# A change to a kernel

A Trainium2 kernel in Tile for eight cores. Each change is traced through the code before it is run; then its result is given, and at the end why.

## The inputs

From the reference program:

~~~python
kernel_name = 'mk_seq_preln_d1_jaxref_r4_847eed'
~~~

The reference program's inputs, by name, type and shape, before any split over the cores:

~~~text
L0_attn_hidden_states: bfloat16 [4, 1024, 512]
L0_attn_attn_norm_w: bfloat16 [512]
L0_attn_q_w: bfloat16 [512, 512]
L0_attn_k_w: bfloat16 [512, 512]
L0_attn_v_w: bfloat16 [512, 1024]
L0_attn_g_w: bfloat16 [512, 1024]
L0_attn_o_w: bfloat16 [1024, 512]
L0_attn_gnorm_w: bfloat16 [128]
L0_attn_mlp_norm_w: bfloat16 [512]
L0_attn_gate_w: bfloat16 [512, 2816]
L0_attn_down_w: bfloat16 [1408, 512]
L0_ffn_w_gate: bfloat16 [512, 2048]
L0_ffn_w_up: bfloat16 [512, 2048]
L0_ffn_w_down: bfloat16 [2048, 512]
~~~

## The kernel

This version passes the check below.

~~~python
import ml_dtypes
import numpy as np
from concourse import mybir
from concourse.libnrt import (
    PhysicalAddress,
    get_dma_mask_from_physical,
    logical_to_physical_core_id,
)
F = mybir.ActivationFunctionType
A = mybir.AluOpType
BF = mybir.dt.bfloat16
F32 = mybir.dt.float32
U16 = mybir.dt.uint16
POOL, SP = mybir.EngineType.Pool, mybir.EngineType.SP
MANUAL = {mybir.EngineType.PE, mybir.EngineType.DVE, mybir.EngineType.Activation}
ORDERED = MANUAL | {POOL}
GROUP = [list(range(8))]
bf16 = ml_dtypes.bfloat16
D, H, DK, DV, T, INTER, FF = 512, 8, 64, 128, 512, 1408, 2048
def input_shard_spec():
    return {"L0_attn_hidden_states": (("core_a", "core_b"), "hbm", None)}
def _peer(arm, r):
    ph = logical_to_physical_core_id(
        arm.logical - arm.logical % 8 + r, arm.node_id_4, trn_type="TRN2"
    )
    return PhysicalAddress.from_phys(ph), get_dma_mask_from_physical(arm.pa.phys, ph)
def _inbound(arm, r):
    ph = logical_to_physical_core_id(
        arm.logical - arm.logical % 8 + r, arm.node_id_4, trn_type="TRN2"
    )
    return bin(get_dma_mask_from_physical(ph, arm.pa.phys)).count("1")
def _tables():
    gamma = 1.0 - 2.0 ** (-5.0 - np.arange(H))
    inv = 1.0 / 10000.0 ** (np.arange(0, DK, 2) / DK)
    p = np.arange(128)
    t = np.arange(T)
    ang = t[None, :] * inv[p % 32][:, None]
    cos = np.cos(ang)
    sgn = np.where(p % 64 < 32, -1.0, 1.0)
    sin = np.sin(ang) * sgn[:, None]
    rq = np.stack([cos, sin], 1) * DK**-0.5
    rk = np.zeros((128, 4, 2, T))
    for ft in range(4):
        g = gamma[2 * ft + p // 64][:, None] ** (-t[None, :].astype(np.float64))
        rk[:, ft, 0] = cos * g
        rk[:, ft, 1] = sin * g
    perm = np.zeros((128, 128))
    perm[p, p ^ 32] = 1.0
    caus = (p[None, :] >= p[:, None]).astype(np.float64)
    rot = np.zeros((128, 4, 128))
    a512 = 512.0 * inv
    for pr in range(4):
        for hh in range(2):
            g5 = gamma[2 * pr + hh] ** 512.0
            for i in range(32):
                c, s = np.cos(a512[i]) * g5, np.sin(a512[i]) * g5
                b = hh * 64
                rot[b + i, pr, b + i] = c
                rot[b + 32 + i, pr, b + i] = s
                rot[b + 32 + i, pr, b + 32 + i] = c
                rot[b + i, pr, b + 32 + i] = -s
    ii = (np.arange(4)[None, :] * 128 + p[:, None]).astype(np.float64)
    eps = 1e-6 * gamma[None, None, :] ** (-2.0 * ii[:, :, None])
    mats = np.concatenate(
        [np.eye(128), perm, caus, rot.reshape(128, 512)], 1
    ).astype(bf16)
    return (
        rq.reshape(128, 1024).astype(bf16),
        rk.reshape(128, 4096).astype(bf16),
        mats,
        eps.reshape(128, 32).astype(np.float32),
    )
def kernel(tc, ins, outs):
    nc = tc.nc
    g = {k[3:]: v for k, v in ins.items()}
    x_in, out = g["attn_hidden_states"], outs[0]
    rq_np, rk_np, mats_np, eps_np = _tables()
    rq_d = nc.inline_tensor(rq_np, name="rope_q")
    rk_d = nc.inline_tensor(rk_np, name="rope_k")
    mats_d = nc.inline_tensor(mats_np, name="mats")
    eps_d = nc.inline_tensor(eps_np, name="epst")
    def load(dst, src):
        nc.sync.dma_start(out=dst, in_=src)
    def wview(name):
        return g[name].rearrange("(k p) n -> p k n", p=128)
    with (
        tc.sbuf_pool(name="keep", bufs=1) as kp,
        tc.psum_pool(name="ps", bufs=8) as pp,
    ):
        def psum(dt=F32):
            return pp.tile([128, 512 if dt == F32 else 1024], dt, name="ps", tag="ps")
        warm = kp.tile([128, T], BF, name="warm")
        nc.vector.memset(warm[:], 0.0)
        x = kp.tile([128, 4, D], BF, name="x")
        xs = x_in[0].rearrange("(t p) d -> p t d", p=128)
        mats = kp.tile([128, 896], BF, name="mats_s")
        ident, perm, caus = mats[:, 0:128], mats[:, 128:256], mats[:, 256:384]
        rot = mats[:, 384:896].rearrange("p (a b) -> p a b", a=4)
        nwa = kp.tile([4, 128], BF, name="nwa")
        nwb = kp.tile([5, 128], BF, name="nwb")
        load(x[:, 0], xs[:, 0])
        load(x[:, 1], xs[:, 1])
        load(mats[:, 0:256], mats_d[:, 0:256])
        load(nwa[:], g["attn_attn_norm_w"].rearrange("(a p) -> a p", p=128))
        epst = kp.tile([128, 4, 8], F32, name="epst_s")
        mhalf = kp.tile([128, 16], F32, name="mhalf")
        nc.vector.memset(mhalf[:], -0.5)
        xp = kp.tile([128, 4, D], F32, name="xp")
        r = kp.tile([128, 4, D], F32, name="r")
        hmT = kp.tile([128, 4, T], BF, name="hmT")
        act = kp.tile([128, 11, T], BF, name="act")
        gate_w = kp.tile([128, 4, 2 * INTER], BF, name="gate_w")
        down_w = kp.tile([128, 11, D], BF, name="down_w")
        wn = kp.tile([128, 16], F32, name="wn")
        V = nc.vector
        ts4 = [slice(t * 128, t * 128 + 128) for t in range(4)]
        def transpose4(dst_ps, src):
            for kt in range(src.shape[-1] // 128):
                nc.tensor.transpose(dst_ps[:, ts(kt)], src[:, ts(kt)], ident)
        def rsqrt(dst, src, eps):
            nc.gpsimd.tensor_scalar(dst, src, eps, None, A.add)
            nc.gpsimd.tensor_tensor(dst, dst, mhalf[:, 0 : dst.shape[-1]], A.pow)
        def ts(i):
            return slice(i * 128, i * 128 + 128)
        def quad(ap_):
            return ap_.rearrange("p (a b) -> p a b", a=4)
        def mlp(ft, lo, hi):
            pg, pu = psum(), psum()
            n = hi - lo
            for dst, off in ((pg, 0), (pu, INTER)):
                for kt in range(4):
                    nc.tensor.matmul(
                        dst[:, 0:n], lhsT=gate_w[:, kt, off + ft * 128 : off + ft * 128 + 128],
                        rhs=hmT[:, kt, lo:hi], start=(kt == 0), stop=(kt == 3),
                    )
            sg = kp.tile([128, T], BF, name="sg", bufs=3)
            nc.scalar.activation(sg[:, 0:n], pg[:, 0:n], F.Silu)
            V.tensor_tensor(act[:, ft, lo:hi], pu[:, 0:n], sg[:, 0:n], A.mult)
        with (
            tc.sbuf_pool(name="attn", bufs=1) as ap,
            tc.manual_schedule(engines=ORDERED),
        ):
            k_w = ap.tile([128, 4, D], BF, name="k_w")
            q_w = ap.tile([128, 4, D], BF, name="q_w")
            v_w = ap.tile([128, 4, 2 * D], BF, name="v_w")
            g_w = ap.tile([128, 4, 2 * D], BF, name="g_w")
            rk = ap.tile([128, 4, 2, T], BF, name="rk")
            rq = ap.tile([128, 2, T], BF, name="rq")
            o_w = ap.tile([128, 8, D], BF, name="o_w")
            load(k_w[:], wview("attn_k_w"))
            load(v_w[:, :, 0:512], wview("attn_v_w")[:, :, 0:512])
            load(x[:, 2], xs[:, 2])
            load(x[:, 3], xs[:, 3])
            load(v_w[:, :, 512:1024], wview("attn_v_w")[:, :, 512:1024])
            load(nwb[0:4, :], g["attn_mlp_norm_w"].rearrange("(a p) -> a p", p=128))
            load(nwb[4:5, :], g["attn_gnorm_w"].rearrange("(a p) -> a p", p=128))
            load(rk[:], rk_d[:, :].rearrange("p (a b c) -> p a b c", a=4, b=2))
            load(q_w[:], wview("attn_q_w"))
            load(rq[:], rq_d[:, :].rearrange("p (b c) -> p b c", b=2))
            load(mats[:, 256:896], mats_d[:, 256:896])
            load(g_w[:], wview("attn_g_w"))
            load(epst[:], eps_d[:, :].rearrange("p (a b) -> p a b", a=4))
            load(o_w[:], wview("attn_o_w"))
            wps = psum()
            def warmup(n, cols):
                for _ in range(n):
                    nc.tensor.matmul(
                        wps[:, 0:cols], lhsT=warm[:, 0:128], rhs=warm[:, 0:cols],
                        start=True, stop=True,
                    )
            mv = ap.tile([128, 4, 2], F32, name="mv")
            sd = ap.tile([128, 4], F32, name="sd")
            rs0 = ap.tile([128, 4], F32, name="rs0")
            r1 = ap.tile([128, 4], F32, name="r1")
            hT3 = ap.tile([128, 3, T], BF, name="hT3")
            hT1 = ap.tile([128, T], BF, name="hT1")
            hT = [hT3[:, k] for k in range(3)] + [hT1[:]]
            sts, xh0 = {}, {}
            def bns(tt):
                sts[tt] = ap.tile([128, 6], F32, name="st", bufs=4)
                V.bn_stats(sts[tt][:], x[:, tt])
            def aggr(tt):
                one = slice(tt, tt + 1)
                V.bn_aggr(mv[:, tt], sts[tt][:])
                V.tensor_scalar(
                    sd[:, one], mv[:, tt, 1:2], 1.0 + 1e-6, 1e-11, A.mult, A.add
                )
                nc.scalar.activation(sd[:, one], sd[:, one], F.Sqrt)
            def normed(tt):
                one = slice(tt, tt + 1)
                V.reciprocal(rs0[:, one], sd[:, one])
                scaled(tt)
            def scaled(tt):
                xh = ap.tile([128, D], BF, name="xh", bufs=4)
                V.tensor_scalar(
                    xh[:], x[:, tt], mv[:, tt, 0:1], rs0[:, tt : tt + 1],
                    A.subtract, A.mult,
                )
                xh0[tt] = xh
            def pool_scale(tt):
                one = slice(tt, tt + 1)
                V.bn_aggr(mv[:, tt], sts[tt][:])
                nc.gpsimd.tensor_scalar(
                    sd[:, one], mv[:, tt, 1:2], 1.0 + 1e-6, 1e-11, A.mult, A.add
                )
                nc.gpsimd.tensor_tensor(rs0[:, one], sd[:, one], mhalf[:, 0:1], A.pow)
            def xtr(tt):
                pt, p1 = psum(BF), psum(BF)
                for kt in range(4):
                    dst = p1[:, 0:128] if kt == 3 else pt[:, ts(kt)]
                    nc.tensor.transpose(dst, xh0[tt][:, ts(kt)], ident)
                xh0[tt] = pt, p1
            def evac(tt):
                pt, p1 = xh0[tt]
                if tt < 2:
                    nc.scalar.activation(
                        hT1[:, ts(tt)], p1[:, 0:128], F.Copy, scale=w1[:, 3:4]
                    )
                else:
                    V.tensor_scalar(hT1[:, ts(tt)], p1[:, 0:128], w1[:, 3:4], None, A.mult)
                V.tensor_tensor(
                    hT3[:, :, ts(tt)], quad(pt[:, 0:512])[:, 0:3],
                    w1[:, 0:3].unsqueeze(2).broadcast_to([128, 3, 128]), A.mult,
                )
            kr = ap.tile([128, 4, T], BF, name="kr")
            qr = ap.tile([128, 4, T], BF, name="qr")
            v = ap.tile([128, 4, 2 * D], BF, name="v")
            gs = ap.tile([128, 4, 2 * D], BF, name="gs")
            raws = {}
            def proj(w, ft, key, lo, hi):
                p1 = psum()
                n = hi - lo
                for kt in range(4):
                    nc.tensor.matmul(
                        p1[:, 0:n], lhsT=w[:, kt, ts(ft)], rhs=hT[kt][:, lo:hi],
                        start=(kt == 0), stop=(kt == 3),
                    )
                if key not in raws:
                    raws[key] = ap.tile([128, T], BF, name="raw", bufs=5)
                nc.scalar.activation(raws[key][:, lo:hi], p1[:, 0:n], F.Copy)
            def swap(key):
                raw = raws[key]
                sw = ap.tile([128, T], BF, name="sw", bufs=3)
                for b in range(4):
                    c = b ^ 1
                    nc.gpsimd.tensor_copy(
                        sw[b * 32 : b * 32 + 32], raw[c * 32 : c * 32 + 32]
                    )
                raws["s", key] = sw
            def pswap(key):
                p2 = psum()
                nc.tensor.matmul(p2[:], lhsT=perm, rhs=raws[key][:], start=True, stop=True)
                raws["s", key] = p2
            def rope(key, res, ft, cs, sn):
                raw, sw = raws.pop(key), raws.pop(("s", key))
                t1 = ap.tile([128, T], BF, name="t1", bufs=3)
                t2 = ap.tile([128, T], BF, name="t2", bufs=3)
                V.tensor_tensor(t1[:], raw[:], cs, A.mult)
                V.tensor_tensor(t2[:], sw[:], sn, A.mult)
                V.tensor_tensor(res[:, ft], t1[:], t2[:], A.add)
            def krope(ft):
                rope(("k", ft), kr, ft, rk[:, ft, 0], rk[:, ft, 1])
            def qrope(ft):
                rope(("q", ft), qr, ft, rq[:, 0], rq[:, 1])
            def tokproj(w, dst, fn, tt, hf):
                p1 = psum()
                cols = slice(hf * 512, hf * 512 + 512)
                for kt in range(4):
                    nc.tensor.matmul(
                        p1[:], lhsT=hT[kt][:, ts(tt)], rhs=w[:, kt, cols],
                        start=(kt == 0), stop=(kt == 3),
                    )
                nc.scalar.activation(dst[:, tt, cols], p1[:], fn)
            snap = []
            for i in range(4):
                s = ap.tile([128, 4, 256], BF, name=f"snap{i}")
                nc.gpsimd.memset(s[:], 0.0)
                snap.append(s)
            recv = ap.tile([128, 4, 256], BF, name="recv")
            nc.gpsimd.memset(recv[:], 0.0)
            kT = ap.tile([128, 4, D], BF, name="kT")
            U = []
            def state(tt):
                if not U:
                    U.extend([psum(), psum()])
                for pr in range(4):
                    nc.tensor.matmul(
                        U[pr // 2][:, (pr % 2) * 256 : (pr % 2) * 256 + 256],
                        lhsT=kT[:, tt, ts(pr)],
                        rhs=v[:, tt, pr * 256 : pr * 256 + 256],
                        start=(tt == 0 and pr % 2 == 0), stop=(tt == 3),
                        skip_group_check=True,
                    )
                for u in range(2):
                    uv = U[u][:].rearrange("p (a b) -> p a b", a=2)
                    for hh in range(2):
                        rows = slice(hh * 64, hh * 64 + 64)
                        dst, src = snap[tt][rows, u * 2 : u * 2 + 2, ts(hh)], uv[rows, :, ts(hh)]
                        if u:
                            V.tensor_copy(dst, src)
                        else:
                            nc.scalar.activation(dst, src, F.Copy)
            def ktrans_ft(tt):
                pt = psum(BF)
                for ft in range(4):
                    nc.tensor.transpose(pt[:, ts(ft)], kr[:, ft, ts(tt)], ident)
                V.tensor_copy(kT[:, tt], pt[:, 0:512])
            def gp(i):
                tokproj(g_w, gs, F.Silu, i // 2, i % 2)
            def vp(i):
                tokproj(v_w, v, F.Copy, i // 2, i % 2)
            def kp_(ft, lo, hi):
                proj(k_w, ft, ("k", ft), lo, hi)
            def qp(ft):
                proj(q_w, ft, ("q", ft), 0, T)
            def base(c):
                nc.gpsimd.tensor_scalar(
                    xp[:, c], x[:, c], mv[:, c, 0:1], r1[:, c : c + 1],
                    A.subtract, A.mult,
                )
            bns(0)
            aggr(0)
            bns(1)
            warmup(8, 512)
            pw = psum(BF)
            nc.tensor.transpose(pw[:, 0:4], nwa[:], ident[0:4, 0:4])
            w1, w2, wgn = wn[:, 0:4], wn[:, 4:8], wn[:, 8:9]
            warmup(1, 384)
            normed(0)
            xtr(0)
            V.tensor_copy(w1, pw[:, 0:4])
            aggr(1)
            evac(0)
            normed(1)
            warmup(1, 512)
            for ft in range(4):
                kp_(ft, 0, 128)
            xtr(1)
            with tc.collective(
                replica_groups=GROUP, shared_outs=[recv[:]], sems=1,
                alternate_barrier_sems=True,
            ) as cc:
                evac(1)
                bns(2)
                pool_scale(2)
                bns(3)
                pool_scale(3)
                vp(0)
                scaled(2)
                for ft in range(4):
                    kp_(ft, 128, 256)
                scaled(3)
                rsqrt(r1[:], mv[:, :, 1], 1e-5)
                vp(2)
                nc.scalar.activation(sd[:, 2:3], sd[:, 0:1], F.Silu)
                xtr(2)
                evac(2)
                vp(1)
                xtr(3)
                pw2 = psum(BF)
                nc.tensor.transpose(pw2[:, 0:5], nwb[:], ident[0:5, 0:5])
                evac(3)
                V.tensor_copy(wn[:, 4:9], pw2[:, 0:5])
                vp(3)
                kp_(0, 256, 512)
                kp_(1, 256, 512)
                swap(("k", 1))
                for c in range(4):
                    base(c)
                kp_(2, 256, 512)
                pswap(("k", 0))
                krope(0)
                kp_(3, 256, 512)
                pswap(("k", 2))
                krope(2)
                vp(4)
                pswap(("k", 3))
                krope(3)
                krope(1)
                vp(5)
                vp(6)
                vp(7)
                ktrans_ft(0)
                ktrans_ft(1)
                qp(0)
                state(0)
                ktrans_ft(2)
                qp(1)
                state(1)
                ktrans_ft(3)
                pswap(("q", 0))
                qrope(0)
                qp(2)
                state(2)
                pswap(("q", 1))
                qrope(1)
                qp(3)
                state(3)
                for arm in tc.SwitchCoreId([POOL], n=128):
                    me = arm.logical % 8
                    if me % 2 == 0:
                        pa, mask = _peer(arm, me + 1)
                        cc.remote_dma(
                            recv[:].rearrange("p a b -> p (a b)"),
                            snap[3][:].rearrange("p a b -> p (a b)"),
                            remote_sem=cc.sems[0],
                            pid=pa.pnc, routing_id=pa.rid, dma_engine_mask=mask,
                        )
                    else:
                        cc.wait_entry_barrier(synchronizes=[recv[:]])
                        cc.wait_inc(
                            cc.sems[0], _inbound(arm, me - 1), acquire=[recv[:]]
                        )
            nc.gpsimd.memset(gate_w[:, 0, 0:1], 0.0)
            nc.gpsimd.memset(down_w[:, 0, 0:1], 0.0)
            load(gate_w[:], wview("attn_gate_w"))
            load(down_w[:], wview("attn_down_w"))
            T0 = ap.tile([128, 4, 256], BF, name="T0")
            Tc = [T0]
            def inflow():
                for u in range(2):
                    p1 = psum()
                    for b in range(2):
                        pr = u * 2 + b
                        nc.tensor.matmul(
                            p1[:, b * 256 : b * 256 + 256], lhsT=rot[:, pr],
                            rhs=recv[:, pr], start=True, stop=True,
                        )
                    nc.scalar.activation(
                        T0[:, u * 2 : u * 2 + 2].rearrange("p a b -> p (a b)"),
                        p1[:], F.Copy,
                    )
            def carry(c):
                s = ap.tile([128, 4, 256], BF, name=f"Tc{c}")
                V.tensor_tensor(s[:], snap[c - 1][:], T0[:], A.add)
                Tc.append(s)
            scs, pos, ogs = {}, {}, {}
            def scores(c):
                sc = ap.tile([128, 2, 4, 128], BF, name="sc", bufs=4)
                for par in range(2):
                    p1 = psum()
                    rows = slice(par * 64, par * 64 + 64)
                    for i in range(4):
                        nc.tensor.matmul(
                            p1[:, ts(i)], lhsT=kr[rows, i, ts(c)],
                            rhs=qr[rows, i, ts(c)], start=True, stop=True,
                        )
                    V.tensor_tensor(
                        sc[:, par], quad(p1[:]),
                        caus.unsqueeze(1).broadcast_to([128, 4, 128]), A.mult,
                    )
                scs[c] = sc
            def attend(c):
                sc = scs.pop(c)
                for u in range(2):
                    p1 = psum()
                    for i in range(4):
                        h = u * 4 + i
                        nc.tensor.matmul(
                            p1[:, ts(i)], lhsT=sc[:, h % 2, h // 2], rhs=v[:, c, ts(h)],
                            start=(i == 0), stop=False, skip_group_check=True,
                        )
                    for b in range(2):
                        pr = u * 2 + b
                        nc.tensor.matmul(
                            p1[:, b * 256 : b * 256 + 256],
                            lhsT=qr[:, pr, ts(c)], rhs=Tc[c][:, pr],
                            start=False, stop=True, skip_group_check=True,
                        )
                    pos[c, u] = p1
            def squares(c, u):
                ss = ap.tile([128, 4], F32, name="ss", bufs=6)
                rs = ap.tile([128, 4], F32, name="rs", bufs=6)
                for i in range(4):
                    jk = ap.tile([128, 128], BF, name="jk", bufs=2)
                    nc.scalar.activation(
                        jk[:], pos[c, u][:, ts(i)], F.Square, scale=DV**-0.5,
                        accum_out=ss[:, i : i + 1],
                    )
                nc.gpsimd.tensor_tensor(
                    ss[:], ss[:], epst[:, c, u * 4 : u * 4 + 4], A.add
                )
                nc.gpsimd.tensor_tensor(rs[:], ss[:], mhalf[:, 0:4], A.pow)
                rss[c, u] = rs
            rss = {}
            def ogate(c, u):
                if u == 0:
                    ogs[c] = ap.tile([128, 2 * D], BF, name="og", bufs=2)
                rs, p1 = rss.pop((c, u)), pos.pop((c, u))
                for i in range(4):
                    h = u * 4 + i
                    V.scalar_tensor_tensor(
                        ogs[c][:, ts(h)], p1[:, ts(i)], rs[:, i : i + 1],
                        gs[:, c, ts(h)], A.mult, A.mult,
                    )
            oTs, ops_, hms = {}, {}, {}
            def otrans(c):
                og = ogs.pop(c)
                pt = psum(BF)
                pts = (pt[:, 0:512], psum(BF)[:, 0:512] if c == 3 else pt[:, 512:1024])
                for u in range(2):
                    transpose4(pts[u], og[:, u * 512 : u * 512 + 512])
                oTs[c] = pts, [
                    ap.tile([128, 4, 128], BF, name=f"oT{u}", bufs=3) for u in range(2)
                ]
            def half(t, u):
                return t[u][:].rearrange("p a b -> p (a b)")
            def oTa(c):
                pts, oT = oTs[c]
                nc.scalar.activation(half(oT, 0), pts[0], F.Copy, scale=wgn)
            def oTb(c):
                pts, oT = oTs[c]
                V.tensor_scalar(half(oT, 1), pts[1], wgn, None, A.mult)
            def oproj(c):
                _, oT = oTs.pop(c)
                p1 = psum()
                for h in range(8):
                    nc.tensor.matmul(
                        p1[:], lhsT=oT[h // 4][:, h % 4], rhs=o_w[:, h],
                        start=(h == 0), stop=(h == 7),
                    )
                ops_[c] = p1
            def resid(c):
                V.tensor_tensor(r[:, c], ops_.pop(c)[:], xp[:, c], A.add)
            def rsq(c):
                jk2 = ap.tile([128, D], BF, name="jk2")
                s2 = ap.tile([128, 3], F32, name="s2", bufs=4)
                nc.scalar.activation(
                    jk2[:], r[:, c], F.Square, scale=D**-0.5, accum_out=s2[:, 0:1]
                )
                rsqrt(s2[:, 1:2], s2[:, 0:1], 1e-6)
                rss[c] = s2
            def hmid(c):
                hm = ap.tile([128, D], BF, name="hm", bufs=2)
                V.tensor_scalar(hm[:], r[:, c], rss.pop(c)[:, 1:2], None, A.mult)
                hms[c] = hm
            def htrans(c):
                pt = psum(BF)
                transpose4(pt, hms.pop(c))
                V.tensor_tensor(
                    hmT[:, :, ts(c)], quad(pt[:, 0:512]),
                    w2.unsqueeze(2).broadcast_to([128, 4, 128]), A.mult,
                )
                nc.gpsimd.tensor_tensor(r[:, c], r[:, c], x[:, c], A.add)
            gp(0)
            pswap(("q", 2))
            qrope(2)
            gp(1)
            pswap(("q", 3))
            qrope(3)
            gp(2)
            scores(0)
            scores(1)
            inflow()
            carry(1)
            gp(3)
            attend(0)
            squares(0, 0)
            squares(0, 1)
            carry(2)
            attend(1)
            squares(1, 0)
            squares(1, 1)
            scores(2)
            gp(4)
            ogate(0, 0)
            gp(5)
            ogate(0, 1)
            carry(3)
            attend(2)
            squares(2, 0)
            squares(2, 1)
            scores(3)
            ogate(1, 0)
            gp(6)
            otrans(0)
            oTa(0)
            oTb(0)
            ogate(1, 1)
            attend(3)
            squares(3, 0)
            squares(3, 1)
            ogate(2, 0)
            oproj(0)
            otrans(1)
            oTa(1)
            ogate(2, 1)
            oTb(1)
            gp(7)
            resid(0)
            otrans(2)
            oTa(2)
            oTb(2)
            rsq(0)
            ogate(3, 0)
            oproj(1)
            resid(1)
            rsq(1)
            hmid(0)
            ogate(3, 1)
            oproj(2)
            hmid(1)
            otrans(3)
            oTa(3)
            oTb(3)
            htrans(0)
            htrans(1)
            resid(2)
            rsq(2)
            oproj(3)
            hmid(2)
            resid(3)
            rsq(3)
            mlp(0, 0, 256)
            mlp(1, 0, 256)
            htrans(2)
            hmid(3)
            mlp(2, 0, 256)
            mlp(3, 0, 256)
            mlp(4, 0, 256)
            htrans(3)
            for ft in range(5, 11):
                mlp(ft, 0, 256)
            for ft in range(11):
                mlp(ft, 256, 512)
        with (
            tc.sbuf_pool(name="ffn", bufs=1, reuse_waits="tile") as fp,
            tc.manual_schedule(engines=MANUAL),
        ):
            parts = [(0, 0, 512), (1, 0, 512), (2, 0, 512), (3, 0, 256), (3, 256, 512)]
            every = [
                fp.tile([128, 8, hi - lo], BF, name=f"every{i}")
                for i, (tt, lo, hi) in enumerate(parts)
            ]
            h2T = fp.tile([128, 4, T], BF, name="h2T")
            wg = fp.tile([128, 4, FF], BF, name="wg")
            wu = fp.tile([128, 4, FF], BF, name="wu")
            wd = fp.tile([128, 4, 4, D], BF, name="wd")
            load(wg[:], wview("ffn_w_gate"))
            load(wu[:], wview("ffn_w_up"))
            load(
                wd[:],
                g["ffn_w_down"].rearrange("(b p q) n -> p b q n", p=128, q=4),
            )
            xhs = {}
            def mdown(tt, *mid):
                p1 = psum()
                for ft in range(11):
                    if ft == 4:
                        for fn, arg in mid:
                            fn(arg)
                    nc.tensor.matmul(
                        p1[:], lhsT=act[:, ft, ts(tt)], rhs=down_w[:, ft],
                        start=(ft == 0), stop=(ft == 10),
                    )
                V.tensor_tensor(r[:, tt], p1[:], r[:, tt], A.add)
                st = fp.tile([128, 6], F32, name="st2", bufs=2)
                mv2 = fp.tile([128, 4], F32, name="mv2", bufs=4)
                V.bn_stats(st[:], r[:, tt])
                V.bn_aggr(mv2[:, 0:2], st[:])
                rsqrt(mv2[:, 3:4], mv2[:, 1:2], 1e-5)
                xh = fp.tile([128, D], BF, name="xh2", bufs=2)
                V.tensor_scalar(
                    xh[:], r[:, tt], mv2[:, 0:1], mv2[:, 3:4], A.subtract, A.mult
                )
                xhs[tt] = xh
            def xtrans(tt):
                pt = psum(BF)
                transpose4(pt, xhs.pop(tt))
                nc.scalar.activation(h2T[:, :, ts(tt)], quad(pt[:, 0:512]), F.Copy)
            wgv = wg[:].rearrange("p k (b n q) -> p k b q n", b=4, q=4)
            wuv = wu[:].rearrange("p k (b n q) -> p k b q n", b=4, q=4)
            hhs, hss = {}, {}
            def gateup(gb, q, lo, hi):
                n = hi - lo
                w = 256 // n
                if q == 0:
                    hhs[gb, lo] = (
                        fp.tile([128, 4, 256], BF, name="hh", bufs=3),
                        fp.tile([128, 4, 256], BF, name="a", bufs=3),
                    )
                hh, a = (t_[:, q : q + w, 0:n] for t_ in hhs[gb, lo])
                pg, pu = psum(), psum()
                for dst, wv in ((pg, wgv), (pu, wuv)):
                    for i in range(w):
                        for kt in range(4):
                            nc.tensor.matmul(
                                dst[:, i * n : i * n + n],
                                lhsT=wv[:, kt, gb, q + i], rhs=h2T[:, kt, lo:hi],
                                start=(i == 0 and kt == 0), stop=(kt == 3),
                                skip_group_check=True,
                            )
                sg = kp.tile([128, T], BF, name="sg", bufs=3)
                nc.scalar.activation(sg[:, 0:256], pg[:, 0:256], F.Silu)
                def grp(t_):
                    return t_[:, 0:256].rearrange("p (i t) -> p i t", i=w)
                def mult():
                    V.tensor_tensor(hh, grp(pu), grp(sg), A.mult)
                def mag():
                    nc.scalar.activation(a, hh, F.Abs)
                return mult, mag
            def sparsify(gb, lo, hi, eng):
                hh, a = hhs.pop((gb, lo))
                n = hi - lo
                sl = slice(0, n)
                def tmp(name, *shape, bufs=2):
                    return fp.tile([128, *shape, 256], BF, name=name, bufs=bufs)[..., sl]
                hs = fp.tile([128, 4, 256], BF, name="hs", bufs=6)
                for tt in range(lo // 128, hi // 128):
                    hss[gb, tt] = hs[:, :, tt * 128 - lo : tt * 128 - lo + 128]
                av = a[:].rearrange("p (i j) t -> p i j t", j=2)[:, :, :, sl]
                mx, mn, g2 = tmp("mx", 2), tmp("mn", 2), tmp("g2", 2, 2)
                dd, D2 = tmp("dd", 2, bufs=1), tmp("D2", 2)
                kpm = tmp("kpm", 2, 2)
                V.tensor_tensor(mx, av[:, :, 0], av[:, :, 1], A.max)
                V.tensor_tensor(mn, av[:, :, 0], av[:, :, 1], A.min)
                V.tensor_tensor(g2[:, :, 1], av[:, :, 0], av[:, :, 1], A.is_ge)
                yield
                V.tensor_tensor(dd[:, 0], mn[:, 0], mx[:, 1], A.is_ge)
                V.tensor_tensor(dd[:, 1], mn[:, 1], mx[:, 0], A.is_gt)
                V.tensor_tensor(g2[:, :, 0], av[:, :, 0], av[:, :, 1], A.is_lt)
                V.tensor_tensor(D2, dd, dd[:, ::-1], A.subtract)
                yield
                V.tensor_tensor(
                    kpm, D2.unsqueeze(2).broadcast_to([128, 2, 2, n]), g2, A.is_ge
                )
                yield
                eng.tensor_tensor(
                    hs[:, :, sl], hh[:, :, sl], kpm.rearrange("p i j t -> p (i j) t"),
                    A.mult,
                )
            pd = {}
            def down(gb, tt, halves=((0, 512),)):
                for lo, hi in halves:
                    key = tt, lo
                    if key not in pd:
                        pd[key] = psum()
                    for q in range(4):
                        nc.tensor.matmul(
                            pd[key][:, 0 : hi - lo],
                            lhsT=hss[gb, tt][:, q], rhs=wd[:, gb, q, lo:hi],
                            start=(gb == 0 and q == 0), stop=(gb == 3 and q == 3),
                            skip_group_check=True,
                        )
            mdown(0)
            mdown(1)
            mdown(2)
            mdown(3, (xtrans, 0), (xtrans, 1))
            mags = []
            def flush():
                while mags:
                    mags.pop()()
            def unit(gb, lo, hi, sparse, after=None, dense=0, eng=V, lag=False):
                steps = iter(sparse or ())
                for q in range(0, 4, 256 // (hi - lo)):
                    mult, mag = gateup(gb, q, lo, hi)
                    if not dense:
                        next(steps, None)
                    mult()
                    flush()
                    mags.append(mag)
                    if dense:
                        for _ in range(dense):
                            next(steps, None)
                    for fn, *args in (after or {}).get(q, ()):
                        fn(*args)
                if not lag:
                    flush()
                return sparsify(gb, lo, hi, eng)
            def finish(cc, i):
                tt, lo, hi = parts[i]
                ob = every[i][:, 0]
                if tt < 3:
                    raw = fp.tile([128, 512], F32, name="raw", bufs=2)
                    nc.scalar.activation(raw[:], pd[tt, lo][:], F.Copy)
                    nc.gpsimd.tensor_tensor(ob, raw[:], r[:, tt], A.add)
                else:
                    V.tensor_tensor(
                        ob, pd[tt, lo][:, 0 : hi - lo], r[:, tt, lo:hi], A.add
                    )
                for arm in tc.SwitchCoreId([POOL, SP], n=128):
                    me = arm.logical % 8
                    if me:
                        pa, mask = _peer(arm, 0)
                        cc.remote_dma(
                            every[i][:, me], ob, remote_sem=cc.sems[i],
                            pid=pa.pnc, routing_id=pa.rid, dma_engine_mask=mask,
                            local_sem=cc.sems[5],
                        )
                    else:
                        if i == 0:
                            cc.wait_entry_barrier(synchronizes=[])
                        cc.wait_inc(
                            cc.sems[i], sum(_inbound(arm, q) for q in range(1, 8)),
                            acquire=[every[i][:]],
                        )
                        nc.sync.dma_start(
                            out=out.rearrange("b (s c p) d -> p (b s) c d", s=2, p=128)[
                                :, :, tt, lo:hi
                            ],
                            in_=every[i][:],
                        )
            sp = unit(0, 0, 256, None)
            for e in every:
                nc.gpsimd.memset(e[:], 0.0)
            xtrans(2)
            xtrans(3)
            with tc.collective(
                replica_groups=GROUP, shared_outs=[e[:] for e in every], sems=6,
                alternate_barrier_sems=True,
            ) as cc:
                def pair(gb, tt):
                    return {1: [(down, gb, tt)], 3: [(down, gb, tt + 1)]}
                sp = unit(1, 0, 256, sp)
                sp = unit(2, 0, 256, sp, pair(0, 0))
                sp = unit(3, 0, 256, sp, pair(1, 0))
                kw = dict(dense=2, lag=True)
                sp = unit(0, 256, 384, sp, {2: [(down, 2, 0)]}, **kw)
                sp = unit(1, 256, 384, sp, {2: [(down, 2, 1)]}, **kw)
                sp = unit(2, 256, 384, sp, {2: [(down, 0, 2)]}, **kw)
                sp = unit(3, 256, 384, sp, {2: [(down, 3, 0)]}, **kw)
                sp = unit(0, 384, 512, sp, {0: [(finish, cc, 0)], 2: [(down, 1, 2)]}, **kw)
                sp = unit(1, 384, 512, sp, {2: [(down, 3, 1)]}, **kw)
                sp = unit(
                    2, 384, 512, sp,
                    {0: [(finish, cc, 1), (down, 2, 2)], 2: [(down, 3, 2)]}, **kw,
                )
                sp = unit(3, 384, 512, sp, {0: [(finish, cc, 2)]}, **kw)
                cuts = [c[1:] for c in parts[3:]]
                down(0, 3, cuts)
                down(1, 3, cuts)
                flush()
                down(2, 3, cuts)
                for _ in sp:
                    pass
                for i, cut in enumerate(cuts):
                    down(3, 3, [cut])
                    finish(cc, 3 + i)
                for arm in tc.SwitchCoreId([POOL], n=128):
                    if arm.logical % 8:
                        _, mask = _peer(arm, 0)
                        cc.wait_inc(
                            cc.sems[5], bin(mask).count("1") * 5,
                            acquire_for_writing=[e[:, 0] for e in every],
                            block_collective=True,
                        )
~~~

## The check

Each version is built for the chip and then run in the instruction-level simulator with its race detector on. The run must end, and the outputs must be finite and agree with the reference within bounds. A version can fail by a data race, a semaphore race, a deadlock, NaN or inf, wrong values, a read of memory that it has not written, or a refusal by the build. The simulator fills memory that was never written with NaN and refuses most reads of bytes that still belong to an earlier tile. Tile gives a tile its slot at its first write; tiles of one tag take their slots in the order in which the code first writes them, while other ready work may be reordered; a deadlock over slots is found when the kernel is built.

## Change 1, to the kernel above

~~~diff
--- before.py
+++ after.py
@@ -296,7 +296,7 @@
                     for hh in range(2):
                         rows = slice(hh * 64, hh * 64 + 64)
                         dst, src = snap[tt][rows, u * 2 : u * 2 + 2, ts(hh)], uv[rows, :, ts(hh)]
-                        if u:
+                        if u and tt < 3:
                             V.tensor_copy(dst, src)
                         else:
                             nc.scalar.activation(dst, src, F.Copy)
@@ -391,6 +391,7 @@
                 pswap(("q", 0))
                 qrope(0)
                 qp(2)
+                swap(("q", 2))
                 state(2)
                 pswap(("q", 1))
                 qrope(1)
@@ -543,7 +544,6 @@
                 )
                 nc.gpsimd.tensor_tensor(r[:, c], r[:, c], x[:, c], A.add)
             gp(0)
-            pswap(("q", 2))
             qrope(2)
             gp(1)
             pswap(("q", 3))
@@ -627,7 +627,8 @@
             tc.sbuf_pool(name="ffn", bufs=1, reuse_waits="tile") as fp,
             tc.manual_schedule(engines=MANUAL),
         ):
-            parts = [(0, 0, 512), (1, 0, 512), (2, 0, 512), (3, 0, 256), (3, 256, 512)]
+            parts = [(0, 0, 512), (1, 0, 512)]
+            parts += [(tt, lo, lo + 256) for tt in (2, 3) for lo in (0, 256)]
             every = [
                 fp.tile([128, 8, hi - lo], BF, name=f"every{i}")
                 for i, (tt, lo, hi) in enumerate(parts)
@@ -729,6 +730,46 @@
                     hs[:, :, sl], hh[:, :, sl], kpm.rearrange("p i j t -> p (i j) t"),
                     A.mult,
                 )
+            def sparsify_last(gb, lo, hi):
+                hh, a = (t_[:, :, 0 : hi - lo] for t_ in hhs[gb, lo])
+                n = hi - lo
+                def tmp(name, *shape, bufs=2):
+                    return fp.tile([128, *shape, 256], BF, name=name, bufs=bufs)[..., 0:n]
+                hs = hss[gb, lo // 128] = tmp("hs", 4, bufs=6)
+                mx, mn, g2 = tmp("mx", 2), tmp("mn", 2), tmp("g2", 2, 2)
+                dd, D2 = tmp("dd", 2, bufs=1), tmp("D2", 2)
+                kpm = tmp("kpm", 2, 2)
+                def mags(i):
+                    pr = slice(2 * i, 2 * i + 2)
+                    V.tensor_scalar(
+                        a[:, pr].bitcast(U16), hh[:, pr].bitcast(U16), 0x7FFF, None,
+                        A.bitwise_and,
+                    )
+                def comp(dst, i, op):
+                    V.tensor_tensor(dst, a[:, 2 * i], a[:, 2 * i + 1], op)
+                mags(0)
+                yield
+                for dst, op in ((mx[:, 0], A.max), (mn[:, 0], A.min)):
+                    comp(dst, 0, op)
+                for j, op in ((1, A.is_ge), (0, A.is_lt)):
+                    comp(g2[:, 0, j], 0, op)
+                yield
+                mags(1)
+                for dst, op in ((mx[:, 1], A.max), (mn[:, 1], A.min)):
+                    comp(dst, 1, op)
+                comp(g2[:, 1, 1], 1, A.is_ge)
+                V.tensor_tensor(dd[:, 0], mn[:, 0], mx[:, 1], A.is_ge)
+                V.tensor_tensor(dd[:, 1], mn[:, 1], mx[:, 0], A.is_gt)
+                comp(g2[:, 1, 0], 1, A.is_lt)
+                V.tensor_tensor(D2, dd, dd[:, ::-1], A.subtract)
+                for i in range(2):
+                    V.tensor_tensor(
+                        kpm[:, i], D2[:, i].unsqueeze(1).broadcast_to([128, 2, n]),
+                        g2[:, i], A.is_ge,
+                    )
+                for i in range(2):
+                    pr = slice(2 * i, 2 * i + 2)
+                    V.tensor_tensor(hs[:, pr], hh[:, pr], kpm[:, i], A.mult)
             pd = {}
             def down(gb, tt, halves=((0, 512),)):
                 for lo, hi in halves:
@@ -770,14 +811,16 @@
             def finish(cc, i):
                 tt, lo, hi = parts[i]
                 ob = every[i][:, 0]
-                if tt < 3:
-                    raw = fp.tile([128, 512], F32, name="raw", bufs=2)
-                    nc.scalar.activation(raw[:], pd[tt, lo][:], F.Copy)
-                    nc.gpsimd.tensor_tensor(ob, raw[:], r[:, tt], A.add)
+                if (tt, lo) in pd:
+                    acc = pd[tt, lo][:, 0 : hi - lo]
                 else:
-                    V.tensor_tensor(
-                        ob, pd[tt, lo][:, 0 : hi - lo], r[:, tt, lo:hi], A.add
-                    )
+                    acc = pd[tt, 0][:, lo:hi]
+                if i in (2, 4, 5):
+                    V.tensor_tensor(ob, acc, r[:, tt, lo:hi], A.add)
+                else:
+                    raw = fp.tile([128, 512], F32, name="raw", bufs=2)[:, 0 : hi - lo]
+                    nc.scalar.activation(raw, acc, F.Copy)
+                    nc.gpsimd.tensor_tensor(ob, raw, r[:, tt, lo:hi], A.add)
                 for arm in tc.SwitchCoreId([POOL, SP], n=128):
                     me = arm.logical % 8
                     if me:
@@ -785,7 +828,7 @@
                         cc.remote_dma(
                             every[i][:, me], ob, remote_sem=cc.sems[i],
                             pid=pa.pnc, routing_id=pa.rid, dma_engine_mask=mask,
-                            local_sem=cc.sems[5],
+                            local_sem=cc.sems[6],
                         )
                     else:
                         if i == 0:
@@ -806,7 +849,7 @@
             xtrans(2)
             xtrans(3)
             with tc.collective(
-                replica_groups=GROUP, shared_outs=[e[:] for e in every], sems=6,
+                replica_groups=GROUP, shared_outs=[e[:] for e in every], sems=7,
                 alternate_barrier_sems=True,
             ) as cc:
                 def pair(gb, tt):
@@ -815,32 +858,45 @@
                 sp = unit(2, 0, 256, sp, pair(0, 0))
                 sp = unit(3, 0, 256, sp, pair(1, 0))
                 kw = dict(dense=2, lag=True)
-                sp = unit(0, 256, 384, sp, {2: [(down, 2, 0)]}, **kw)
-                sp = unit(1, 256, 384, sp, {2: [(down, 2, 1)]}, **kw)
-                sp = unit(2, 256, 384, sp, {2: [(down, 0, 2)]}, **kw)
-                sp = unit(3, 256, 384, sp, {2: [(down, 3, 0)]}, **kw)
-                sp = unit(0, 384, 512, sp, {0: [(finish, cc, 0)], 2: [(down, 1, 2)]}, **kw)
-                sp = unit(1, 384, 512, sp, {2: [(down, 3, 1)]}, **kw)
+                pool = dict(kw, eng=nc.gpsimd)
+                sp = unit(0, 256, 384, sp, {2: [(down, 2, 0)]}, **pool)
+                sp = unit(1, 256, 384, sp, {2: [(down, 2, 1)]}, **pool)
+                sp = unit(2, 256, 384, sp, {2: [(down, 0, 2)]}, **pool)
+                sp = unit(3, 256, 384, sp, {2: [(down, 3, 0)]}, **pool)
+                sp = unit(0, 384, 512, sp, {0: [(finish, cc, 0)], 2: [(down, 1, 2)]}, **pool)
+                sp = unit(1, 384, 512, sp, {2: [(down, 3, 1)]}, **pool)
                 sp = unit(
-                    2, 384, 512, sp,
-                    {0: [(finish, cc, 1), (down, 2, 2)], 2: [(down, 3, 2)]}, **kw,
-                )
-                sp = unit(3, 384, 512, sp, {0: [(finish, cc, 2)]}, **kw)
-                cuts = [c[1:] for c in parts[3:]]
-                down(0, 3, cuts)
-                down(1, 3, cuts)
+                    2, 384, 512, sp, {0: [(finish, cc, 1)], 2: [(down, 2, 2)]}, **kw
+                )
+                cuts = [c[1:] for c in parts[4:]]
+                mult, _ = gateup(3, 0, 384, 512)
+                last = sparsify_last(3, 384, 512)
+                mult()
                 flush()
+                next(last)
+                next(sp)
+                next(sp)
+                next(last)
+                down(3, 2)
+                finish(cc, 2)
+                finish(cc, 3)
+                mult, _ = gateup(3, 2, 384, 512)
+                for gb in range(2):
+                    down(gb, 3, cuts)
+                for _ in sp:
+                    pass
                 down(2, 3, cuts)
-                for _ in sp:
+                mult()
+                for _ in last:
                     pass
                 for i, cut in enumerate(cuts):
                     down(3, 3, [cut])
-                    finish(cc, 3 + i)
+                    finish(cc, 4 + i)
                 for arm in tc.SwitchCoreId([POOL], n=128):
                     if arm.logical % 8:
                         _, mask = _peer(arm, 0)
                         cc.wait_inc(
-                            cc.sems[5], bin(mask).count("1") * 5,
+                            cc.sems[6], bin(mask).count("1") * len(parts),
                             acquire_for_writing=[e[:, 0] for e in every],
                             block_collective=True,
                         )
~~~

### Trace

1. Hunks in order.
 - `state`: for tt=3 all four `snap[3]` evacuations go to ACT.
 - `swap(("q", 2))` is added after `qp(2)` (Pool, tag `sw`); `pswap(("q", 2))` goes, with its PSUM tile.
 - `parts` grows from five to six; token tile 2 is cut into 256-column halves.
 - `sparsify_last` is new: tags `hs`, `mx`, `mn`, `g2`, `dd`, `D2`, `kpm`, and a uint16 AND into `a`.
 - `finish` picks `acc` from `pd`; parts 2, 4 and 5 add on DVE, the others use ACT and Pool.
 - The local semaphore moves to `cc.sems[6]`, with `sems=7`.
 - Six units take `eng=nc.gpsimd`; the last unit is unrolled by hand; the final wait counts `len(parts)`.

2. `if u and tt < 3`. For tt=3 ACT copies `uv[rows, :, ts(hh)]` for u=0,1 and hh=0,1: four copies into the same `snap[3]` slices as before. ACT may read PSUM and write SBUF bf16. The `remote_dma` of `snap[3]` comes later in code and depends on all four. Closed.

3. Who writes `sw` for q2? `swap` reads `raws["q",2]`, fully written by `proj(..., 0, T)`, and four Pool copies cover partitions 0-31, 32-63, 64-95 and 96-127 from c = b^1. That is the same map as `perm` (p ^ 32). `raws["s", key]` is set before `qrope(2)` pops it. `sw` has three buffers and only k1 used one earlier. The DVE multiply now has two SBUF inputs, both starting at partition 0, so the quadrant warning in the Trainium skill's VectorE page does not bite. Pool is ordered here: the swap precedes `SwitchCoreId`, and its only input is ACT's copy, which no later Pool wait gates. Removing a PSUM tile only loosens the slots.

4. Sizes of `every`: 8·512, 8·512, then four of 8·256, bf16: 8+8+4·4 = 32 KiB per partition, as before (8·3+4·2). All are memset in `for e in every` and listed in `shared_outs`. No new tag appears elsewhere, and `tmp("hs", 4, bufs=6)` has the shape [128,4,256] already used.

5. Semaphores. Parts 0 to 5 signal `cc.sems[0..5]`; does any part share the local one? Index 6 is used only as `local_sem`, so part 5 on sems[5] does not collide. The peer's final wait is bits(mask)·6, and `finish` is called with 0, 1, 2, 3, then 3+1+i → 4, 5: six sends, each adding its mask count. Core 0 waits per part on seven inbound counts. They match.

6. `finish` indices. i=2: (2,0,256), key (2,0) present, `acc = pd[2,0][:, 0:256]`. i=3: (2,256,512), key (2,256) absent, `acc = pd[2,0][:, 256:512]`. i=4 and 5: keys (3,0) and (3,256) exist from `cuts = parts[4:]`, with 256 columns each. DVE reads and ACT reads of bank pd[2,0] could collide; the PSUM page says even read against read raises an error. Both accesses belong to one PSUM tile, and Tile serializes two engines within one bank of a tensor. Closed. Is pd[2,0] complete? `down(0,2)` in unit (2,256), `down(1,2)` in (0,384), `down(2,2)` in (2,384), `down(3,2)` just before `finish(cc, 2)`. Yes. pd[0] closes in unit (3,256), before finish 0; pd[1] in (1,384), before finish 1.

7. `hs` slots, six. Number h0..h3 (lo=0), h4..h7 (lo=256), h8..h11 (lo=384). h6 is written in unit (3,256) and takes h0's slot, read last by `down(0,1)` in unit (2,0). h8, in unit (1,384), takes h2's: `down(2,1)` in (1,256). h9, in (2,384), takes h4's: `down(0,2)` in (2,256). h10 takes h5's: `down(1,2)`, in (0,384). h11 takes h3's: `down(3,1)` in (1,384). Every release is earlier in PE order than the need.

8. Pool writes h4..h9. Operands `hs`, `hh`, `kpm` are all SBUF, so GpSimd may take them. Could Pool on core 0, held by `wait_inc` of part 0 or 1, stop h8 or h9 for ever? That wait needs only the peers' sends; a peer's sends need its own engines and the entry barrier, not core 0's later sums. It delays, with no cycle. `hh` (3 buffers): tile (3,384) needs (0,384), last read by h8's Pool multiply. `kpm` for the last unit needs (1,384), read by h9. Both readers are emitted earlier.

9. The unrolled tail. After `unit(2, 384, 512, ..., lag=True)`, `mags` holds the second Abs of unit 2. `gateup(3,0)` makes the `hhs[3,384]` tiles and `sparsify_last` is lazy. `mult()` writes hh rows 0-1; `flush()` puts out the pending Abs, so `next(sp)` reads a complete `a`. First `next(last)`: AND on rows 0-1, which exist. Two `next(sp)`: mx, mn, g2, then dd, D2. Second `next(last)`: pair 0 comparisons. `gateup(3,2)` finds `hhs[3,384]`, since `sparsify_last` indexes without popping. `for _ in sp` writes kpm and h10 on DVE, before `down(2,3)`. The second `mult()` fills rows 2-3 before `mags(1)`. No read precedes its write.

10. Does the single `dd` buffer lock? sp's dd is first written at its second step and last read by D2 there; last's dd is written after the final resume. mx, mn, g2, D2: two buffers, with (1,384) already finished (two trips of two nexts exhaust it). PSUM at the tail: pd[2,0], two pairs pg/pu, two cuts: seven of eight, and the first pair frees early.

11. Values. Pairs (0,1) and (2,3) match `(i j)` with j=2. dd, D2 and g2 use the same operators. `D2[:, i].unsqueeze(1)` over [128,2,n] is the per-i slice of the former broadcast. The inner `mags` is local and leaves the list alone. The AND with 0x7FFF on uint16 views clears the bf16 sign; the Trainium skill's page on DVE scalar operands says bitwise streams and immediates pass raw, so it equals Abs.

12. Weighing: no step leaves a fault. The riskiest new access is the uint16 AND into `a` with its interleaved generator; `mult()` before each `mags(i)`, both in DVE order, closes it. What remains is the builder's treatment of that immediate and of seven collective semaphores. The forecast is that it passes.

Verdict before the run: it passes the check (chance of passing: 82 in 100).

### Result

The version passed the check.

## Why change 1 passed

A near version read memory that it had not written, or went out of bounds:

~~~text
concourse.bass_interp.WorkerFailure: Worker process crashed during simulation: 1 (exit code 1), 5 (exit code 1)
Worker 1 raised RuntimeError: Attempt to read data for sbuf tensor hs_2704 (id: 335) accessed memory that's potentially conflicting with
- hs_2053 (line 709, id: 271)
(The other workers' errors are in this exception's `raised`, and on stderr.)
~~~

From that version to this one:

~~~diff
--- before.py
+++ after.py
@@ -882,8 +882,9 @@
                 finish(cc, 3)
                 mult, _ = gateup(3, 2, 384, 512)
-                for gb in range(3):
+                for gb in range(2):
                     down(gb, 3, cuts)
                 for _ in sp:
                     pass
+                down(2, 3, cuts)
                 mult()
                 for _ in last:
~~~

The easiest place to break is the hand-unrolled tail. The first resume of `sp` already enters the tile of unit (2, 384) in `hss`, but the multiply that writes it follows the generator's third `yield`. The two `next(sp)` calls stop at the second `yield`, after `D2`. So at that point `hss[2, 3]` exists and holds nothing. `for _ in sp: pass` resumes it twice more: `kpm`, then `eng.tensor_tensor(hs[:, :, sl], ...)` on DVE. This version issues `down(2, 3, cuts)` only after that loop.

The near version ran `for gb in range(3): down(gb, 3, cuts)` before the loop, so its `down(2, 3, cuts)` read the tile as `lhsT` before any write. A tile gets its slot at its first write, and only a write earlier in the code can be waited for. The bytes therefore still belonged to an older `hs`. The message says this: a read of `hs_2704` conflicts with `hs_2053`; likely these are the tiles of (2, 384) and of (1, 256), five first writes earlier. The deciding rule comes from the check's description and the message. Tiles for gb 0 and 1 are safe: four `next` calls in the following unit exhaust each of their generators.

On a chip. No chip run of this version is shown, and a pass in the simulator leaves that open.

The trace in hindsight. Step 9 decided it: "`for _ in sp` writes kpm and h10 on DVE, before `down(2,3)`" is exactly the order the near version lacked. Step 12 then named the uint16 AND as the riskiest access, although the near version failed on `hs`.

Step 8 is false where it has Pool on core 0 "held by `wait_inc` of part 0 or 1" and concludes "It delays, with no cycle". A plain `cc.wait_inc` executes nothing and holds no engine; later accesses of `every[i]` on that core wait, here the output DMA. Its absence of a cycle still holds.

The pass settles step 12's doubts about the builder: the 0x7FFF immediate and seven semaphores were accepted.

To carry over. When a generator registers its output tile at the first resume but writes it at the last, and a loop over it is unrolled by hand, count the resumes and check that the one that writes comes in the code before the first matmul that reads the tile.
